# A change to a kernel

A Trainium2 kernel in raw Bass. Each change is traced through the code before it is run; then its result is given, and at the end why.

## The inputs

From the reference program:

~~~python
kernel_name = 'mk_decoder_preln_d1_seqx_r8_495d3c'
~~~

The reference program's inputs, by name, type and shape:

~~~text
x: float32 [4, 256, 256]
ctx_512: float32 [4, 256, 64]
L0_attn_Wqkv: float32 [768, 256]
L0_attn_Wout: float32 [256, 256]
L0_xattn_Wq: float32 [64, 64]
L0_xattn_Wk: float32 [64, 64]
L0_xattn_gamma_raw: float32 []
L0_ffn_gate_w: float32 [256, 64]
L0_ffn_bias: float32 [64]
L0_ffn_w_gate: float32 [64, 256, 96]
L0_ffn_w_up: float32 [64, 256, 96]
L0_ffn_w_down: float32 [64, 96, 256]
L0_ffn_ws_gate: float32 [256, 96]
L0_ffn_ws_up: float32 [256, 96]
L0_ffn_ws_down: float32 [96, 256]
~~~

## The kernel

This version passes the check below. Parts that the changes do not touch are left out, as marked.

~~~python
from contextlib import ExitStack
import numpy as np
import concourse.bass as bass
from concourse import mybir
F32 = mybir.dt.float32
BF16 = mybir.dt.bfloat16
I32 = mybir.dt.int32
ALU = mybir.AluOpType
ACT = mybir.ActivationFunctionType
AX = mybir.AxisListType.X
P = 128
B, S, E = 4, 256, 256
T = B * S
NT = T // P
TPB = S // P
H, D = 16, 16
# ... lines 17 to 19 left out
NE, KE, FF = 64, 6, 96
NG, KG = 8, 4
CAP = 2 * (2 * 128 * KE // NE)
CP = 64
# ... lines 24 to 30 left out
RA = 8
RP = 22
# ... lines 33 to 45 left out
EPS = 1e-5
NEG = -1e30
TERMS_Q = (0, 0, 0, 1, 1, 2)
TERMS_K = (0, 1, 2, 0, 1, 0)
KT = len(TERMS_Q) * D
HPC = P // D
STEPS = [(step[:-1] if step[0] not in "FGZ" else step[0], int(step[-1] if step[0] not in "FGZ" else step[1:])) for step in """
# ... lines 53 to 62 stand in the diff
AREAS = {"gen": [], "proj": [], "unit": [], "out": []}
# ... lines 64 to 73 stand in the diff
        AREAS["out"] += [(0, _b - 1), (1, _b - 1)]
    if _st[0] == "U":
        _n = int(_st[1])
        AREAS["unit"] += [(T_UNITS[_n], _b - 1)] * (_b >= 1) + [(S_UNITS[_n], _b)] * (_b < B)
# ... lines 78 to 83 stand in the diff
    slot_dram = nc.dram_tensor("slot_rows", [SLOTS, ROW], F32, kind="Internal").ap()
    z_dram = nc.dram_tensor("expert_rows", [T * 8, E], F32, kind="Internal").ap()
    with ExitStack() as ctx:
# ... lines 87 to 90 left out
        def sem(name):
            return ctx.enter_context(nc.semaphore(name))
        res = sb("res", [P, NT, E])
        rows = sb("rows", [P, NT, ROW])
        x3 = rows[:, :, 0:E]
        meta = rows[:, :, E:ROW].rearrange("p t (e v) -> p t e v", v=2)
        x3T = sb("x3T", [P, 2, T])
        adj = sb("adj", [P, NT, S])
        ring = sb("ring", [P, RA, 2, 2, 2, FF])
        ring_dn = sb("ring_dn", [P, RA, 2, E])
        identf = sb("identf", [P, P])
        identb = sb("identb", [P, P], BF16)
        tri = sb("tri", [P, P], BF16)
        ones = sb("ones", [P, P], BF16)
        gatew = sb("gatew", [P, 2, NE])
        wsgu = sb("wsgu", [P, 2, 2 * FF])
        wsdn = sb("wsdn", [FF, E])
        biasb = sb("biasb", [P, NE])
# ... lines 109 to 113 left out
        keep = sb("keep", [P, 4, NE])
        mv = sb("mv", [P, 3, TPB, 2])
        st6 = sb("st6", [P, TPB, 6])
        rstd = sb("rstd", [P, 3, TPB])
        srs = sb("srs", [P, TPB])
        gam = sb("gam", [P, 4])
        blank = sb("blank", [P, ROW])
        zero = blank[:, 0:E]
        cexp = sb("cexp", [P, 2])
        shift = sb("shift", [P, 3, TPB])
        grow = sb("grow", [P, TPB])
# ... lines 125 to 128 left out
        def cut(phase, *shape, dt=F32):
            n = int(np.prod(shape))
            words = n if dt != BF16 else (n + 1) // 2
            a = arena[:, at[phase]:at[phase] + words]
            at[phase] += words
            if dt != F32:
                a = a.bitcast(dt)
            names = "abcde"[:len(shape)]
            if len(shape) > 1:
                a = a.rearrange(f"p ({' '.join(names)}) -> p {' '.join(names)}",
                                **{k: v for k, v in zip(names[1:], shape[1:])})
            return a
        AT = "attention"
# ... lines 142 to 153 left out
        wo = cut(AT, 2, E)
        masks, masksT = cut(AT, P, dt=BF16), cut(AT, P, dt=BF16)
        sel = cut(AT, H, dt=BF16)
        late = ring[:, RA - 6:].rearrange("p r e c g f -> p (r e c g f)")[:, 0:H * S].bitcast(BF16).rearrange("p (a h s) -> p a h s", a=2, h=H)
# ... lines 158 to 167 left out
        onT = cut(AT, 2, S)
        rec = cut(AT, TPB, H)
        mix = otok
# ... lines 171 to 175 left out
        MO = "moe"
        score = cut(MO, NT, NE)
        sbias = cut(MO, NT, NE)
        hi1, lo1 = cut(MO, NT * NG, 4), cut(MO, NT * NG, 4)
        hi2, lo2, ta2, tb2 = (cut(MO, NT * NG, 2) for _ in range(4))
        hi3, lo3, ta3, tb3 = (cut(MO, NT * NG, 1) for _ in range(4))
        gsum = cut(MO, NT, 12)
# ... lines 183 to 189 stand in the diff
        eout = cut(MO, NT, NE + 2)
        selb = cut(MO, 2 * NT - 1, NE, dt=BF16)
        wsel = cut(MO, NT, NE)
        wsum = cut(MO, NT)
        kept = cut(MO, NT, NE)
        goal = cut(MO, NT, NE)
        rank = cut(MO, NT, NE)
# ... lines 197 to 217 left out
        unit = pb("unit", [P, 2, 1024])
        proj = pb("proj", [P, 1024])
        gen = pb("gen", [P, 512])
        outp = pb("outp", [P, 512])
# ... lines 222 to 236 left out
        full = {a: sem(f"{a}_full") for a in AREAS}
        free = {"gen": sem("gen_free"), "proj": sem("proj_free"), "out": sem("out_free"),
                "unit": [sem("unit_free0"), sem("unit_free1")]}
        ident_ready, pads_ready, const_ready, order_ready, pick_ready, moe_pads = (
            sem(n) for n in ("ident_ready", "pads_ready", "const_ready", "order_ready", "pick_ready", "moe_pads"))
# ... lines 242 to 247 stand in the diff
        x3_ready = sem("x3_ready")
        sel_ready, place_ready = sem("sel_ready"), sem("place_ready")
        sh_act = sem("sh_act")
        index_ready = sem("index_ready")
# ... lines 252 to 256 left out
        def filled(eng, area, name):
            eng.wait_ge(full[area], nth(area, name) + 1)
        def emptied(eng, area, name):
            n = nth(area, name)
            if area == "unit":
                eng.wait_ge(free["unit"][n % 2], n // 2 + 1)
            else:
                eng.wait_ge(free[area], n + 1)
        def unit_free(name):
            return free["unit"][nth("unit", name) % 2]
        def unit_at(name):
            return unit[:, nth("unit", name) % 2, :]
        def gate_up_weights(p):
            s = p % RP
            if s < RA:
                return ring[:, s].rearrange("p e c g f -> p e c (g f)")
            return ring2[:, s - RA, 0:8 * FF].rearrange("p (e c n) -> p e c n", e=2, c=2)
# ... lines 274 to 279 stand in the diff
            src = slot_dram[(2 * g + e) * PPG * CAP:(2 * g + e + 1) * PPG * CAP].rearrange("(s q) w -> s (q w)", q=PPG)
            eng.dma_start(xg[CP * e:CP * e + CAP, g % NX].rearrange("p q w -> p (q w)"), src).then_inc(slots_in[g % NX], 16)
        block = ctx.enter_context(nc.Block())
        @block.sync
        def _(sp):
# ... lines 285 to 299 left out
            def ring_fill(p):
                sp.dma_start(gate_up_weights(p).rearrange("p e c n -> p (e c n)"), w_gu[p]).then_inc(ring_in[p % RP], 16)
                sp.dma_start(down_weights(p)[0:FF].rearrange("p e n -> p (e n)"), w_dn[p]).then_inc(ring_in[p % RP], 16)
            def stack(b, j):
                sp.wait_ge((part0, part1, part2)[j], b + 1)
                for a, dst, terms in ((0, qst, TERMS_Q), (1, kst, TERMS_K)):
                    src = parts[b % 2][:, j, 2 * a:2 * a + 2, :].rearrange("p c s -> p (c s)")
                    for n, term in enumerate(terms):
# ... lines 308 to 314 stand in the diff
                        filled(sp, "unit", (T_UNITS[-1], b - 3))
                    for j in range(3):
                        stack(b, j)
                    if b == B - 1:
                        sp.wait_ge(zero_ready, 1)
                        sp.dma_start(slot_dram.rearrange("(a p) w -> p a w", p=P), blank[:, :].unsqueeze(1).broadcast_to((P, SLOTS // P, ROW))).then_inc(blank_out, 16)
# ... lines 321 to 333 stand in the diff
                slot_half(sp, g, 0)
            for p in range(NP - RP):
                sp.wait_ge(y_full, HOME[p] + 1)
# ... lines 337 to 354 left out
        def _(pe):
            mm = nc.tensor.matmul
            def claim(area, name):
                n = nth(area, name)
                if area == "unit":
                    if n >= 2:
                        pe.wait_ge(free["unit"][n % 2], n // 2)
                elif n >= 1:
                    pe.wait_ge(free[area], n)
# ... lines 364 to 465 left out
            def last_outputs(b):
# ... lines 467 to 478 stand in the diff
                for t in range(TPB):
                    for hg in range(4):
                        last = nc.tensor.transpose(proj[:, (4 * t + hg) * P:(4 * t + hg + 1) * P], oT[:, hg, t * P:(t + 1) * P], identf[:, :])
                last.then_inc(full["proj"], 1)
            def heads_by_dim(b):
                claim("gen", ("onT", b))
                emptied(pe, "proj", ("otok", b))
                for c in range(2):
                    for t in range(TPB):
# ... lines 488 to 516 stand in the diff
                for g in range(2):
# ... lines 518 to 520 left out
            def shared_out(n):
                area, to = (("unit", unit_at(("sd", 0))), ("proj", proj))[n]
                claim(area, ("sd", n))
                emptied(pe, "unit", ("sg", n))
                for j in range(4):
                    t = 4 * n + j
# ... lines 527 to 541 stand in the diff
            def tokens_in(n):
# ... lines 543 to 623 left out
        def _(sc):
            steps = [0]
            act_fn = nc.scalar.activation
            def link(ins):
                steps[0] += 1
                ins.then_inc(act_step, 1)
                sc.wait_ge(act_step, steps[0])
# ... lines 631 to 642 left out
            def gates(u):
                if u == 0:
                    sc.wait_ge(gamma_in, 16)
                    act_fn(gam[:, 1:2], gam[:, 0:1], ACT.Sigmoid).then_inc(gamma_sig, 1)
                act_fn(adj[:, 4 * u:4 * u + 4, :].rearrange("p t s -> p (t s)"), unit_at(("sim", u)), ACT.Sigmoid,
# ... lines 648 to 654 stand in the diff
            def rows_of(b):
                return res[:, TPB * b:TPB * b + TPB, :]
            def norm1(b):
                if b >= 2:
                    filled(sc, "gen", ("xnT", b - 2))
                spread(xn[:, b % 2], rows_of(b), "ln1", b).then_inc(xn_ready, 1)
# ... lines 661 to 671 stand in the diff
                nc.scalar.copy(xnT[:, b % 2].rearrange("p c s -> p (c s)"), gen[:, :]).then_inc(free["gen"], 1)
            def values(b):
# ... lines 674 to 712 left out
            def output_dims(b):
# ... lines 714 to 732 stand in the diff
                    run[stage](b)
# ... lines 734 to 764 left out
        def _(gp):
            steps = [0]
            def link(ins):
                steps[0] += 1
                ins.then_inc(pool_step, 1)
                gp.wait_ge(pool_step, steps[0])
# ... lines 771 to 775 left out
            gp.wait_ge(ident_ready, 1)
# ... lines 777 to 782 stand in the diff
                pool.tensor_scalar(nmean[:, :], mv[:, k, :, 0], -1.0, None, ALU.mult)
                link(pool.tensor_scalar(srs[:, :], mv[:, k, :, 1], EPS, None, ALU.add))
                link(pool.tensor_tensor(rstd[:, k, :], srs[:, :], cexp[:, 0:1].broadcast_to((P, TPB)), ALU.pow))
                if kind == "ln2":
                    link(pool.tensor_scalar(rstd[:, k, :], rstd[:, k, :], gam[:, 2:3], None, ALU.mult))
                    link(pool.tensor_scalar(grow[:, :], rstd[:, k, :], 1.0, None, ALU.add))
                pool.tensor_tensor(shift[:, k, :], nmean[:, :], rstd[:, k, :], ALU.mult).then_inc(norm_ready, 1)
                gp.wait_ge(norm_ready, n + 1)
# ... lines 791 to 847 left out
            def routing_constants(_):
# ... lines 849 to 852 left out
                link(pool.memset(gpick, NEG))
# ... lines 854 to 859 stand in the diff
            def place_rows(n):
                if n and len(placements) == NT * KE:
                    gp.wait_ge(blank_out, 16)
                for _ in range(min(n, len(placements))):
                    done = NT * KE - len(placements)
                    t, k = placements.pop(0)
                    if done < TPB * KE and done % 2 == 0 and 0 <= done // 2 - 1 < len(T_UNITS) - 1:
                        filled(gp, "unit", (T_UNITS[done // 2 - 1], B - 1))
                    gp.wait_ge(place_ready, [t0 <= t < t1 for t0, t1 in GROUPS].index(True) + 1)
# ... lines 869 to 875 stand in the diff
                    constants()
# ... lines 877 to 884 stand in the diff
            place_rows(TPB * KE)
            def scatter(p):
                gp.wait_ge(y_free, p + 1)
# ... lines 888 to 894 stand in the diff
                scatter(p)
        @block.vector
        def _(ve):
            steps = [0]
            v = nc.vector
            def mark(ins):
                steps[0] += 1
                ins.then_inc(dve_step, 1)
                return steps[0]
            def need(n):
                ve.wait_ge(dve_step, n)
            def link(ins):
                need(mark(ins))
# ... lines 908 to 941 left out
            def stats(kind, b, src):
                k = int(kind[2]) - 1
                if NORMS.index((kind, b)):
                    ve.wait_ge(var_ready, NORMS.index((kind, b)))
                ends = [mark(v.bn_stats(st6[:, t, :], src[:, t, :])) for t in range(TPB)]
                if kind == "ln1" and b:
                    ve.wait_ge(xn_ready, b)
                if kind == "ln3" and b:
                    ve.wait_ge(x3_ready, b)
                for t in range(TPB):
                    need(ends[t])
                    ins = v.bn_aggr(mv[:, k, t, :], st6[:, t, :])
                ins.then_inc(var_ready, 1)
# ... lines 955 to 962 left out
            def rows_of(b):
                return res[:, TPB * b:TPB * b + TPB, :]
            def adj_of(b):
                return adj[:, TPB * b:TPB * b + TPB, :]
# ... lines 967 to 980 left out
                v.tensor_tensor(qkc, pv, cosb.unsqueeze(1).broadcast_to((P, 4, S)), ALU.mult).then_inc(free["proj"], 1)
# ... lines 982 to 1003 left out
                    v.tensor_copy(nmT, genb[:, 0:S]).then_inc(free["gen"], 1)
            def maxima(i):
                def step(b):
                    if b == B:
                        return
                    key = S_UNITS[i]
                    _, t, u = key
                    n = P * (t + 1)
                    c = 1024 // n
                    filled(ve, "unit", (key, b))
                    v.tensor_reduce(nmax[:, t, c * u:c * u + c], unit_at((key, b)).rearrange("p (h k) -> p h k", k=n), axis=AX,
                                    op=ALU.max, negate=True).then_inc(unit_free((key, b)), 1)
                return step
            def shift_parts(b):
# ... lines 1018 to 1023 left out
                link(v.tensor_copy(nmp[:, :, 0:H], nmax))
                link(v.tensor_tensor(nmr, nmax, nmp[:, :, 0:H], ALU.subtract))
# ... lines 1026 to 1033 stand in the diff
                link(v.reciprocal(rec, ov[:, :, :, D]))
                if b >= 1:
# ... lines 1036 to 1054 stand in the diff
                ts = slice(t0, t1)
                gs = slice(t0 * NG, t1 * NG)
                if n == 0:
# ... lines 1058 to 1090 stand in the diff
                    yield
                need(done)
                done = mark(v.tensor_copy(gpick[:, ts, 0:KG], gtop[:, ts, 0:KG]))
                yield
                need(done)
                for t in range(t0, t1):
# ... lines 1097 to 1109 stand in the diff
                    yield
                need(done)
                done = mark(v.tensor_copy(epick[:, ts, 0:KE], etop[:, ts, 0:KE]))
# ... lines 1113 to 1126 left out
                done = mark(v.reduce_sum(wsum[:, ts], wsel[:, ts], axis=AX))
                yield
                need(done)
                done = mark(v.reciprocal(wsum[:, ts], wsum[:, ts]))
                yield
# ... lines 1132 to 1139 stand in the diff
                yield
# ... lines 1141 to 1153 stand in the diff
                v.tensor_scalar(place[:, ts], top8[:, ts], -1.0, float(FAR), ALU.mult, ALU.add).then_inc(place_ready, 1)
                yield
# ... lines 1156 to 1170 left out
                v.tensor_tensor(r, r, of, ALU.add).then_inc(free["proj"] if n else unit_free(("sd", 0)), 1)
# ... lines 1172 to 1194 left out
            def one_hot(q):
                v.tensor_scalar(hot[:, q, :], count, slot_token[:, q:q + 1], None, ALU.is_equal).then_inc(hot_ready, 1)
# ... lines 1197 to 1203 stand in the diff
                if stage == "G":
                    route_some(b)
# ... lines 1206 to 1267 left out
    return np.repeat(cos, HPC, axis=0), np.repeat(sin, HPC, axis=0)
def kernel(x, ctx_512, L0_attn_Wqkv, L0_attn_Wout, L0_xattn_Wq, L0_xattn_Wk, L0_xattn_gamma_raw, L0_ffn_gate_w, L0_ffn_bias,
# ... lines 1270 to 1278 left out
    ins = {
        "x": a(x).reshape(T, E),
        "cosT": cos, "sinT": sin,
        "ctxT": a(ctx_512).reshape(T, DC).T,
        "wxT": _np.stack([a(L0_xattn_Wq).T, a(L0_xattn_Wk).T]),
        "wqkvT": _np.concatenate([w.reshape(HPC, 2, D, E).transpose(1, 2, 0, 3).reshape(E, E) for w in wqk] + [a(L0_attn_Wqkv)[2 * E:]]).T,
# ... lines 1285 to 1295 left out
    for name, arr in ins.items():
        arr = _np.ascontiguousarray(arr)
        arrays[f"in_{name}"] = arr
        args.append(nc.dram_tensor(f"in_{name}", arr.shape, _mybir.dt.from_np(arr.dtype), kind="ExternalInput").ap())
    args.append(nc.dram_tensor("out_0", (T, E), _mybir.dt.float32, kind="ExternalOutput").ap())
# ... lines 1301 to 1303 left out
~~~

## The check

Each version is built for the chip and then run in the instruction-level simulator with its race detector on. The run must end, and the outputs must be finite and agree with the reference within bounds. A version can fail by a data race, a semaphore race, a deadlock, NaN or inf, wrong values, a read of memory that it has not written, or a refusal by the build. The simulator fills memory that was never written with NaN and refuses most reads of bytes that still belong to an earlier tile.

## Change 1, to the kernel above

~~~diff
--- before.py
+++ after.py
@@ -53,10 +53,10 @@
     A1a0 X00 X10 A1b0 X20 A1a1 F12 A1c0 A2a0 X21 A1b1 A2b0 F4 A1c1 A2c0 F8 X30 A2d0 MT0 A1a2 A2a1 F4 A1d0 F12 X31 A1b2
     A2b1 A1a3 A1d1 F5 U00 U10 F4 A2c1 F2 U20 U30 A2d1 A1c2 A2a2 U40 R0 F4 A2b2 U50 F1 A2c2 A1d2 A1b3 MS0 F5 A2d2 F7 MT1
     F11 A1c3 U01 D1a0 A2a3 U11 ME0 F3 U21 F7 U31 F1 D1a1 U41 F6 U51 F5 MS1 A2b3 A1d3 A2c3 ME1 F1 MT2 F5 D1b0 D1c0 U02 F7
-    D1d0 U12 A2d3 D1e0 U22 F5 U32 D20 U42 F1 D1a2 U52 F1 MS2 V0 F1 ME2 MT3 D1b1 F5 D1c1 D3a0 F6 D3b0 G9 U03 D1d1 G7 U13
-    F1 D1e1 G7 U23 G4 U33 D21 U43 Z2 F1 G5 Z1 G2 P0 U53 MS3 G5 D3a1 ME3 MT4 D1b2 F4 D3b1 Z3 D1c2 R1 G1 U04 F3 G13 Z1 D1d2
-    F1 Z3 U14 G2 U24 F3 D1e2 Z3 G16 U34 G5 F5 P1 U44 D22 U54 ME4 D1b3 G5 D1a3 Z1 D3a2 F1 D1c3 Z5 G5 D1d3 F2 Z4 F1 G2 D1e3
-    F1 Z2 F1 D3b2 G1 R2 Z1 G48 F1 D23 Z1 P2 Z5 D3a3 F1 D3b3 Z4 F1 R3 MS4 G1
+    D1d0 U12 A2d3 D1e0 U22 F5 U32 D20 U42 F1 D1a2 U52 F1 MS2 V0 F1 ME2 MT3 D1b1 F5 D1c1 N0 D3a0 F6 D3b0 H0 F4 U03 D1d1 F3 U13
+    F1 D1e1 F3 U23 G6 U33 D21 U43 G8 F1 U53 MS3 P0 G12 N1 D3a1 ME3 MT4 D1b2 F4 D3b1 Z2 H1 Z1 D1c2 F2 U04 F5 D1d2 F2 U14 F2
+    U24 F3 D1e2 Z2 R1 G14 U34 D22 Z4 F2 U44 G4 F2 U54 P1 ME4 N2 G4 Z3 D1b3 D3a2 F2 D1c3 D1a3 G4 D1d3 D3b2 R2 D1e3 Z4 G4 D23 Z4 G6 N3 G15 P2
+    D3a3 G4 D3b3 G8 Z4 R3 MS4
 """.split()]
 S_UNITS = [("S", 0, 0), ("S", 0, 1), ("S", 1, 0), ("S", 1, 1), ("S", 1, 2), ("S", 1, 3)]
 T_UNITS = [("T", 1, 0), ("T", 0, 0), ("T", 0, 1), ("T", 1, 1), ("T", 0, 2), ("T", 0, 3)]
@@ -64,10 +64,13 @@
 USES = {"A1b": ("gen", "xnT"), "A1d": ("gen", "v"), "D1a": ("gen", "aT"), "D1d": ("gen", "onT"), "D1e": ("gen", "att"),
         "D3a": ("gen", "x3T"), "D3b": ("gen", "lg"), "X0": ("proj", "QT"), "X1": ("unit", "KT"), "X2": ("unit", "sim"), "A1c": ("proj", "qk"), "D1b": ("proj", "otok"),
         "P": ("gen", "pos")}
+BESIDE = (("D3b", B - 2), ("D3b", B - 1))
+UNIT = (("D1a", B - 1), ("P", 1), ("P", 2))
+LATE = B - 2
 NORMS = []
 for _st, _b in STEPS:
     if _st in USES:
-        AREAS[USES[_st][0]].append((USES[_st][1], _b))
+        AREAS["out" if (_st, _b) in BESIDE else "unit" if (_st, _b) in UNIT else "proj" if (_st, _b) == ("D1e", B - 1) else USES[_st][0]].append((USES[_st][1], _b))
     NORMS += {"A1a": [("ln1", _b)], "D1e": [("ln2", _b)], "D2": [("ln3", _b)]}.get(_st, [])
     if _st == "MT" and _b >= 1:
         AREAS["gen"] += [("mT", _b - 1)]
@@ -78,6 +81,7 @@
 AREAS["unit"] += [("sg", 0), ("sg", 1), ("sd", 0)]
 AREAS["gen"] += [("pos", NG2 - 1)]
 AREAS["proj"] += [("sd", 1)]
+LOGITS = [("out" if ("D3b", n) in BESIDE else "gen", ("lg", n)) for n in range(B)]
 def nth(area, name):
     return AREAS[area].index(name)
 def decoder_kernel(nc, x, cosT, sinT, ctxT, wxT, wqkvT, woT, gamma, gate_w, bias, w_gu, w_dn, ws_gu, ws_dn, out):
@@ -183,7 +187,8 @@
         gtop = cut(MO, NT, 8)
         gpick = cut(MO, NT, 8)
         gout = cut(MO, NT, 12)
-        gpen = cut(MO, NT, NG)
+        twice = cut(MO, TPB, NG, 12)
+        pairs = cut(MO, TPB, NG, 4, 8)
         cand = cut(MO, NT, NE + 2)
         etop = cut(MO, NT, 8)
         epick = cut(MO, NT, 8)
@@ -242,6 +247,8 @@
         zero_ready, ones_ready = sem("zero_ready"), sem("ones_ready")
         gamma_sig, gamma_ready, vaug_ready = sem("gamma_sig"), sem("gamma_ready"), sem("vaug_ready")
         var_ready, norm_ready, spread_ready = sem("var_ready"), sem("norm_ready"), sem("spread_ready")
+        norm_late, x3_last, att_half, mix_scaled = sem("norm_late"), sem("x3_last"), sem("att_half"), sem("mix_scaled")
+        var_late, root_ready, group_ready = sem("var_late"), sem("root_ready"), sem("group_ready")
         xn_ready, shuffled, sin_done, roped, part0, rest_ready, part1, part2 = (
             sem(n) for n in ("xn_ready", "shuffled", "sin_done", "roped", "part0", "rest_ready", "part1", "part2"))
         shift_ready, sim_first, sim_ready, adj_row = (sem(n) for n in ("shift_ready", "sim_first", "sim_ready", "adj_row"))
@@ -274,6 +281,25 @@
         def down_weights(p):
             s = p % RP
             return ring_dn[:, s] if s < RA else ring2[:, s - RA, 8 * FF:].rearrange("p (e n) -> p e n", e=2)
+        def x3_made(eng, b):
+            if b < B - 1:
+                eng.wait_ge(x3_ready, b + 1)
+            else:
+                eng.wait_ge(x3_last, 1)
+        def normed(eng, kind, b):
+            n = NORMS.index((kind, b)) + 1
+            if kind != "ln1" and b >= LATE:
+                eng.wait_ge(norm_late, n - NORMS.index(("ln2", LATE)))
+            else:
+                eng.wait_ge(norm_ready, n)
+        def positions_at(n):
+            if ("P", n) in UNIT:
+                return "unit", unit_at(("pos", n))[:, 0:TPB * NE], unit_free(("pos", n))
+            return "gen", gen[:, 0:TPB * NE], free["gen"]
+        def attention_area(b):
+            return "proj" if b == B - 1 else "gen"
+        def attention_at(b, t):
+            return proj[:, 512 * t:512 * t + E] if b == B - 1 else gen[:, t * E:(t + 1) * E]
         def probs_at(key):
             return prob[:, T_UNITS.index(key), :]
         def slot_half(eng, g, e):
@@ -308,7 +334,9 @@
                         if term == j:
                             to = dst[b % 3][n * D:(n + 1) * D].rearrange("p (g c) s -> p g (c s)", c=2)
                             sp.dma_start(to, src).then_inc(stack_in[b], 16)
-            later = {("A2d", 1): range(0, 1), ("A2d", 2): range(1, RA - 6), ("D3a", 1): range(RA - 6, RA + 5), ("D3a", 3): range(RA + 5, RP)}
+            def fills(*pairs):
+                for p in pairs:
+                    ring_fill(p)
             for stage, b in STEPS:
                 if stage == "A2d":
                     if b >= 3:
@@ -321,13 +349,21 @@
                         zv = z_dram.rearrange("(t p k) n -> t p k n", p=P, k=8)
                         for t in range(NT):
                             sp.dma_start(zv[t, :, 0:KE, :], zero[:, :].unsqueeze(1).broadcast_to((P, KE, E))).then_inc(z_zeroed, 16)
-                if (stage, b) == ("D3a", 1):
+                if (stage, b) in (("A2d", 1), ("A2d", 2)):
+                    ring_fill(b - 1)
+                if (stage, b) == ("U5", 2):
+                    filled(sp, "unit", (T_UNITS[-1], 1))
+                    fills(RA, RA + 1, RA + 2)
+                if (stage, b) == ("U5", 3):
                     filled(sp, "unit", (T_UNITS[-1], 2))
+                    fills(*range(RA - 6, RA))
+                if (stage, b) == ("D1b", 3):
+                    filled(sp, "out", (1, 3))
                     sp.wait_ge(adj_row, B)
-                if (stage, b) == ("D3a", B - 1):
-                    filled(sp, "gen", ("att", B - 1))
-                for p in later.get((stage, b), ()):
-                    ring_fill(p)
+                    fills(RA + 3, RA + 4, *range(RA + 6, RP))
+                if (stage, b) == ("D1e", 3):
+                    filled(sp, "proj", ("att", B - 1))
+                    fills(RA + 5)
             for k in range(KE):
                 sp.wait_ge(placed[k], 16 * NT)
             for g in range(NX):
@@ -467,12 +503,13 @@
                 if b >= 1:
                     pv(b - 1, 3)
             def adjacency_turned(b):
-                claim("gen", ("aT", b))
+                area, to = ("unit", unit_at(("aT", b))) if b == B - 1 else ("gen", gen)
+                claim(area, ("aT", b))
                 pe.wait_ge(adj_row, b + 1)
                 for i in range(TPB):
                     for j in range(TPB):
-                        last = nc.tensor.transpose(gen[:, i * S + j * P:i * S + (j + 1) * P], adj[:, TPB * b + j, i * P:(i + 1) * P], identf[:, :])
-                last.then_inc(full["gen"], 1)
+                        last = nc.tensor.transpose(to[:, i * S + j * P:i * S + (j + 1) * P], adj[:, TPB * b + j, i * P:(i + 1) * P], identf[:, :])
+                last.then_inc(full[area], 1)
             def heads_by_token(b):
                 claim("proj", ("otok", b))
                 emptied(pe, "out", (1, b))
@@ -488,29 +525,33 @@
                         last = nc.tensor.transpose(gen[:, (2 * c + t) * P:(2 * c + t + 1) * P], otok[:, t, c * P:(c + 1) * P], identf[:, :])
                 last.then_inc(full["gen"], 1)
             def project_out(b):
-                claim("gen", ("att", b))
+                claim(attention_area(b), ("att", b))
                 emptied(pe, "gen", ("onT", b))
                 pe.wait_ge(wo_in, 16)
                 for t in range(TPB):
+                    to = attention_at(b, t)
                     for c in range(2):
-                        last = mm(gen[:, t * E:(t + 1) * E], onT[:, c, t * P:(t + 1) * P], wo[:, c, :], start=(c == 0), stop=(c == 1))
-                last.then_inc(full["gen"], 1)
+                        last = mm(to, onT[:, c, t * P:(t + 1) * P], wo[:, c, :], start=(c == 0), stop=(c == 1))
+                    if b == B - 1 and t == 0:
+                        last.then_inc(att_half, 1)
+                last.then_inc(full[attention_area(b)], 1)
             def transpose_x3(b):
                 claim("gen", ("x3T", b))
-                pe.wait_ge(x3_ready, b + 1)
+                x3_made(pe, b)
                 for c in range(2):
                     for t in range(TPB):
                         last = nc.tensor.transpose(gen[:, (2 * c + t) * P:(2 * c + t + 1) * P], x3[:, TPB * b + t, c * P:(c + 1) * P], identf[:, :])
                 last.then_inc(full["gen"], 1)
             def router(b):
-                claim("gen", ("lg", b))
+                area, to = LOGITS[b][0], outp if ("D3b", b) in BESIDE else gen
+                claim(*LOGITS[b])
                 emptied(pe, "gen", ("x3T", b))
                 pe.wait_ge(moe_in, 64)
                 for t in range(TPB):
                     for c in range(2):
                         g = TPB * b + t
-                        last = mm(gen[:, t * NE:(t + 1) * NE], x3T[:, c, g * P:(g + 1) * P], gatew[:, c, :], start=(c == 0), stop=(c == 1))
-                last.then_inc(full["gen"], 1)
+                        last = mm(to[:, t * NE:(t + 1) * NE], x3T[:, c, g * P:(g + 1) * P], gatew[:, c, :], start=(c == 0), stop=(c == 1))
+                last.then_inc(full[area], 1)
             def shared_in(n):
                 claim("unit", ("sg", n))
                 emptied(pe, "gen", ("x3T", 2 * n + 1))
@@ -527,15 +568,16 @@
                     last = mm(to[:, j * E:(j + 1) * E], hsh[0:FF, t * P:(t + 1) * P], wsdn[:, :], start=True, stop=True)
                 last.then_inc(full[area], 1)
             def positions(n):
-                claim("gen", ("pos", n))
+                area, to, _ = positions_at(n)
+                claim(area, ("pos", n))
                 pe.wait_ge(sel_ready, n + 1)
                 pe.wait_ge(order_ready, 1)
                 pe.wait_ge(pick_ready, 1)
                 sf = selb.rearrange("p t e -> p (t e)")
                 t0, t1 = GROUPS[n]
                 for j in range(t1):
-                    last = mm(gen[:, t0 * NE:t1 * NE], ones[:, :] if j else tri[:, :], sf[:, (NT - 1 - j + t0) * NE:(NT - 1 - j + t1) * NE], start=(j == 0), stop=(j == t1 - 1))
-                last.then_inc(full["gen"], 1)
+                    last = mm(to, ones[:, :] if j else tri[:, :], sf[:, (NT - 1 - j + t0) * NE:(NT - 1 - j + t1) * NE], start=(j == 0), stop=(j == t1 - 1))
+                last.then_inc(full[area], 1)
             def keep_clock(n, area=proj):
                 for _ in range(n):
                     mm(area[:, 0:384], ones[:, :], ones[:, :].unsqueeze(1).broadcast_to((P, 3, P)), start=True, stop=True)
@@ -648,7 +690,7 @@
                        scale=1.0 / (HC * (DC // HC) ** 0.5)).then_inc(unit_free(("sim", u)), 1)
             def spread(dst, src, kind, b):
                 k = int(kind[2]) - 1
-                sc.wait_ge(norm_ready, NORMS.index((kind, b)) + 1)
+                normed(sc, kind, b)
                 for t in range(TPB):
                     ins = act_fn(dst[:, t, :], src[:, t, :], ACT.Identity, bias=shift[:, k, t:t + 1], scale=rstd[:, k, t:t + 1])
                 return ins
@@ -661,11 +703,20 @@
             def mixing(b):
                 if b == 0:
                     sc.wait_ge(gamma_ready, 1)
-                sc.wait_ge(norm_ready, NORMS.index(("ln2", b)) + 1)
+                if b == B - 1:
+                    filled(sc, "gen", ("onT", b))
+                    emptied(sc, "unit", ("aT", b))
+                    sc.wait_ge(spread_ready, b)
+                    for t in range(TPB):
+                        act_fn(mix[:, t, :], adj[:, TPB * b + t, :], ACT.Copy, scale=gam[:, 3:4]).then_inc(mix_scaled, 1)
+                    return
+                normed(sc, "ln2", b)
                 for t in range(TPB):
                     ins = act_fn(mix[:, t, :], adj[:, TPB * b + t, :], ACT.Identity, bias=shift[:, 1, t:t + 1], scale=gam[:, 3:4])
                 ins.then_inc(spread_ready, 1)
             def moe_input(b):
+                if b == B - 1:
+                    return
                 spread(x3[:, TPB * b:TPB * b + TPB, :], rows_of(b), "ln3", b).then_inc(x3_ready, 1)
             def norm_dims(b):
                 filled(sc, "gen", ("xnT", b))
@@ -714,19 +765,19 @@
                 filled(sc, "gen", ("onT", b))
                 nc.scalar.copy(onT.rearrange("p c s -> p (c s)"), gen[:, :]).then_inc(free["gen"], 1)
             def x3_dims(b):
-                moe_input(b)
                 filled(sc, "gen", ("x3T", b))
                 nc.scalar.copy(x3T[:, :, b * S:(b + 1) * S], gen[:, :].rearrange("p (c s) -> p c s", c=2)).then_inc(free["gen"], 1)
             def scores(b):
                 if b == 0:
                     filled(sc, "gen", ("v", B - 1))
-                filled(sc, "gen", ("lg", b))
-                act_fn(score[:, TPB * b:TPB * b + TPB, :], gen[:, 0:TPB * NE].rearrange("p (t e) -> p t e", t=TPB), ACT.Sigmoid).then_inc(free["gen"], 1)
+                area, of = LOGITS[b][0], outp if ("D3b", b) in BESIDE else gen
+                filled(sc, *LOGITS[b])
+                act_fn(score[:, TPB * b:TPB * b + TPB, :], of[:, 0:TPB * NE].rearrange("p (t e) -> p t e", t=TPB), ACT.Sigmoid).then_inc(free[area], 1)
             def shared_silu(n):
                 filled(sc, "unit", ("sg", n))
                 act_fn(ssh[0:FF, n * 512:(n + 1) * 512], unit_at(("sg", n))[0:FF, 0:512], ACT.Silu).then_inc(sh_act, 1)
             run = {"X0": lambda b: copy_queries(), "X2": similarity, "X3": gates,
-                   "A1a": norm1, "D2": mixing, "A1b": norm_dims, "A1d": values, "A2b": first_part, "A2d": second_part, "ME": last_outputs,
+                   "A1a": norm1, "D2": mixing, "N": moe_input, "A1b": norm_dims, "A1d": values, "A2b": first_part, "A2d": second_part, "ME": last_outputs,
                    "D1d": output_dims, "D3a": x3_dims, "D3b": scores, **{f"U{n}": exponentials(n) for n in range(6)}}
             for stage, b in STEPS:
                 if stage in run:
@@ -777,6 +828,12 @@
             def inverse_root(kind, b):
                 n = NORMS.index((kind, b))
                 k = int(kind[2]) - 1
+                if kind != "ln1" and b >= LATE:
+                    late = n - NORMS.index(("ln2", LATE))
+                    gp.wait_ge(var_late, late + 1)
+                    gp.wait_ge({"ln2": spread_ready, "ln3": x3_ready}[kind], b)
+                    pool.tensor_tensor(rstd[:, k, :], srs[:, :], cexp[:, 0:1].broadcast_to((P, TPB)), ALU.pow).then_inc(root_ready, 1)
+                    return
                 gp.wait_ge(var_ready, n + 1)
                 if b >= 1:
                     gp.wait_ge({"ln1": xn_ready, "ln2": spread_ready, "ln3": x3_ready}[kind], b)
@@ -854,6 +911,18 @@
                 link(pool.memset(epick, 3 * NEG))
                 link(pool.memset(cand[:, :, NE:], 3 * NEG))
                 pool.memset(selb[:, 0:NT - 1, :], 0.0).then_inc(pick_ready, 1)
+            def group_sums(n):
+                ts = slice(TPB * n, TPB * n + TPB)
+                emptied(gp, *LOGITS[n])
+                if n >= 1:
+                    gp.wait_ge(place_ready, n)
+                g8 = score[:, ts].rearrange("p t (g j) -> p t g j", g=NG)
+                b8 = biasb[:, :].rearrange("p (g j) -> p g j", g=NG).unsqueeze(1).broadcast_to((P, TPB, NG, NE // NG))
+                pool.tensor_tensor(twice[:, :, :, 0:8], g8, b8, ALU.add)
+                link(pool.tensor_tensor(twice[:, :, :, 8:12], g8[:, :, :, 0:4], b8[:, :, :, 0:4], ALU.add))
+                for k in range(4):
+                    end = pool.tensor_tensor(pairs[:, :, :, k, :], twice[:, :, :, 0:8], twice[:, :, :, k + 1:k + 9], ALU.add)
+                end.then_inc(group_ready, 1)
             last_slot = gp.to_reg(SLOTS - 1)
             last_row = gp.to_reg(T * 8 - 1)
             placements = [(t, k) for t in range(NT) for k in range(KE)]
@@ -869,7 +938,7 @@
                     pool.indirect_dma_start(out=slot_dram, out_offset=bass.IndirectOffsetOnAxis(ap=place[:, t, k:k + 1], axis=0),
                                             in_=rows[:, t, :], in_offset=None, bounds_check=last_slot,
                                             oob_is_err=False).then_inc(placed[k], 16)
-            run = {"V": routing_constants, "Z": lambda n: place_rows(min(n, len(placements) - TPB * KE)), "A1a": lambda b: inverse_root("ln1", b), "A2a": times_sin, "A2b": rope_sum, "A2c": first_rest, "A2d": third_part,
+            run = {"H": group_sums, "V": routing_constants, "Z": lambda n: place_rows(min(n, len(placements) - TPB * KE)), "A1a": lambda b: inverse_root("ln1", b), "A2a": times_sin, "A2b": rope_sum, "A2c": first_rest, "A2d": third_part,
                    "D1e": lambda b: inverse_root("ln2", b), "D2": lambda b: inverse_root("ln3", b)}
             for stage, b in STEPS:
                 if (stage, b) == ("X0", 0):
@@ -877,8 +946,8 @@
                 if stage in run:
                     run[stage](b)
             place_rows(NT * KE - TPB * KE - (NT * KE - len(placements)))
-            gp.wait_ge(x3_ready, B)
-            filled(gp, "gen", ("att", B - 1))
+            gp.wait_ge(x3_last, 1)
+            filled(gp, "proj", ("att", B - 1))
             link(pool.memset(xgT, 0.0))
             link(pool.memset(rowi, FAR))
             pool.memset(wslot, 0.0).then_inc(moe_pads, 1)
@@ -888,7 +957,7 @@
                 pool.indirect_dma_start(out=z_dram, out_offset=bass.IndirectOffsetOnAxis(ap=rowi[:, p:p + 1], axis=0),
                                         in_=yrow[:, p % NY, :], in_offset=None, bounds_check=last_row,
                                         oob_is_err=False).then_inc(scattered[p % NY], 16)
-            gp.wait_ge(spread_ready, B)
+            gp.wait_ge(mix_scaled, TPB)
             pool.iota(count, pattern=[[1, T]], base=0, channel_multiplier=0, allow_small_or_imprecise_dtypes=True).then_inc(count_ready, 1)
             gp.wait_ge(z_zeroed, 16 * NT)
             for p in range(NS):
@@ -1026,8 +1095,9 @@
                 link(v.tensor_copy(nmp[:, :, H:2 * H], nmr))
                 v.tensor_tensor(nmp[:, :, 2 * H:3 * H], nmr, nmp[:, :, H:2 * H], ALU.subtract).then_inc(shift_ready, 1)
             def add_transposed(b):
-                filled(ve, "gen", ("aT", b))
-                v.tensor_tensor(adj_of(b), adj_of(b), gen[:, :].rearrange("p (t e) -> p t e", t=TPB), ALU.add).then_inc(free["gen"], 1)
+                area, of, done = ("unit", unit_at(("aT", b))[:, 0:512], unit_free(("aT", b))) if b == B - 1 else ("gen", gen[:, :], free["gen"])
+                filled(ve, area, ("aT", b))
+                v.tensor_tensor(adj_of(b), adj_of(b), of.rearrange("p (t e) -> p t e", t=TPB), ALU.add).then_inc(done, 1)
             def head_average(b):
                 filled(ve, "proj", ("otok", b))
                 ov = proj[:, :].rearrange("p (t h d) -> p t h d", t=TPB, d=32)
@@ -1036,19 +1106,88 @@
                     filled(ve, "gen", ("onT", b - 1))
                 v.tensor_tensor(otok.rearrange("p t (h d) -> p t h d", d=D), ov[:, :, :, 0:D],
                                 rec.unsqueeze(3).broadcast_to((P, TPB, H, D)), ALU.mult).then_inc(free["proj"], 1)
+            def variance_shifted(kind, b):
+                n = NORMS.index((kind, b))
+                k = int(kind[2]) - 1
+                ve.wait_ge(var_ready, n + 1)
+                if (kind, b) == ("ln2", LATE):
+                    ve.wait_ge(norm_ready, n)
+                v.tensor_scalar(srs[:, :], mv[:, k, :, 1], EPS, None, ALU.add).then_inc(var_late, 1)
+            def inverse_root(kind, b):
+                n = NORMS.index((kind, b)) - NORMS.index(("ln2", LATE))
+                k = int(kind[2]) - 1
+                ve.wait_ge(root_ready, n + 1)
+                if kind == "ln3":
+                    ve.wait_ge(x3_ready, b)
+                elif b == LATE:
+                    ve.wait_ge(spread_ready, b)
+                if kind == "ln2":
+                    need(mark(v.tensor_scalar(rstd[:, k, :], rstd[:, k, :], gam[:, 2:3], None, ALU.mult)))
+                    mark(v.tensor_scalar(grow[:, :], rstd[:, k, :], 1.0, None, ALU.add))
+                v.scalar_tensor_tensor(shift[:, k, :], mv[:, k, :, 0], -1.0, rstd[:, k, :], ALU.mult, ALU.mult).then_inc(norm_late, 1)
+                normed(ve, kind, b)
             def attention_residual(b):
-                filled(ve, "gen", ("att", b))
-                v.tensor_tensor(rows_of(b), rows_of(b), gen[:, :].rearrange("p (t e) -> p t e", t=TPB), ALU.add).then_inc(free["gen"], 1)
-                emptied(ve, "gen", ("att", b))
-                stats("ln2", b, rows_of(b))
+                if b < B - 1:
+                    filled(ve, "gen", ("att", b))
+                    v.tensor_tensor(rows_of(b), rows_of(b), gen[:, :].rearrange("p (t e) -> p t e", t=TPB), ALU.add).then_inc(free["gen"], 1)
+                    emptied(ve, "gen", ("att", b))
+                    stats("ln2", b, rows_of(b))
+                else:
+                    ve.wait_ge(var_ready, NORMS.index(("ln2", b)))
+                    ends = []
+                    for t in range(TPB):
+                        if t == 0:
+                            ve.wait_ge(att_half, 1)
+                        else:
+                            filled(ve, "proj", ("att", b))
+                        r = res[:, TPB * b + t, :]
+                        sum_ = v.tensor_tensor(r, r, attention_at(b, t), ALU.add)
+                        if t == 0:
+                            need(mark(sum_))
+                        else:
+                            sum_.then_inc(free["proj"], 1)
+                            emptied(ve, "proj", ("att", b))
+                        ends.append(mark(v.bn_stats(st6[:, t, :], r)))
+                    for t in range(TPB):
+                        need(ends[t])
+                        ins = v.bn_aggr(mv[:, 1, t, :], st6[:, t, :])
+                    ins.then_inc(var_ready, 1)
+                if b >= LATE:
+                    variance_shifted("ln2", b)
             def mixing(b):
-                ve.wait_ge(norm_ready, NORMS.index(("ln2", b)) + 1)
-                ve.wait_ge(spread_ready, b + 1)
+                if b >= LATE:
+                    inverse_root("ln2", b)
+                normed(ve, "ln2", b)
+                if b < B - 1:
+                    ve.wait_ge(spread_ready, b + 1)
+                    for t in range(TPB):
+                        r = res[:, TPB * b + t, :]
+                        end = mark(v.scalar_tensor_tensor(r, r, grow[:, t:t + 1], mix[:, t, :], ALU.mult, ALU.add))
+                    need(end)
+                else:
+                    ends = []
+                    for t in range(TPB):
+                        r = res[:, TPB * b + t, :]
+                        ends.append(mark(v.tensor_scalar(r, r, grow[:, t:t + 1], shift[:, 1, t:t + 1], ALU.mult, ALU.add)))
+                    for t in range(TPB):
+                        r = res[:, TPB * b + t, :]
+                        ve.wait_ge(mix_scaled, t + 1)
+                        need(ends[t])
+                        end = mark(v.tensor_tensor(r, r, mix[:, t, :], ALU.add))
+                    need(end)
+                stats("ln3", b, rows_of(b))
+                if b >= LATE:
+                    variance_shifted("ln3", b)
+            def moe_input(b):
+                if b >= LATE:
+                    inverse_root("ln3", b)
+                if b < B - 1:
+                    return
                 for t in range(TPB):
-                    r = res[:, TPB * b + t, :]
-                    end = mark(v.scalar_tensor_tensor(r, r, grow[:, t:t + 1], mix[:, t, :], ALU.mult, ALU.add))
-                need(end)
-                stats("ln3", b, rows_of(b))
+                    ins = v.tensor_scalar(x3[:, TPB * b + t, :], res[:, TPB * b + t, :], rstd[:, 2, t:t + 1], shift[:, 2, t:t + 1], ALU.mult, ALU.add)
+                    if t < TPB - 1:
+                        mark(ins)
+                ins.then_inc(x3_last, 1)
             def routing(n):
                 t0, t1 = GROUPS[n]
                 nt = t1 - t0
@@ -1058,33 +1197,40 @@
                     ve.wait_ge(stack_in[B - 1], 16 * 2 * len(TERMS_Q))
                     filled(ve, "gen", ("v", B - 1))
                     ve.wait_ge(pick_ready, 1)
-                emptied(ve, "gen", ("lg", (t1 - 1) // TPB))
-                done = mark(v.tensor_tensor(sbias[:, ts], score[:, ts], biasb[:, :].unsqueeze(1).broadcast_to((P, nt, NE)), ALU.add))
-                yield
-                g8 = sbias[:, ts].rearrange("p t (g j) -> p (t g) j", j=NE // NG)
-                need(done)
-                hi = mark(v.tensor_tensor(hi1[:, gs], g8[:, :, 0:4], g8[:, :, 4:8], ALU.max))
-                yield
-                lo = mark(v.tensor_tensor(lo1[:, gs], g8[:, :, 0:4], g8[:, :, 4:8], ALU.min))
-                yield
-                for h, l, ho, lw, ta, tb, w in ((hi1, lo1, hi2, lo2, ta2, tb2, 2), (hi2, lo2, hi3, lo3, ta3, tb3, 1)):
-                    h, l, ho, lw, ta, tb = (a[:, gs] for a in (h, l, ho, lw, ta, tb))
-                    need(hi)
-                    hi_next = mark(v.tensor_tensor(ho, h[:, :, 0:w], h[:, :, w:2 * w], ALU.max))
+                if n < LATE:
+                    ve.wait_ge(group_ready, n + 1)
+                    biased = twice[:, :, :, 0:8]
+                    done = mark(v.tensor_reduce(gsum[:, ts, 0:NG], pairs.rearrange("p t g k j -> p t g (k j)"), axis=AX, op=ALU.max))
                     yield
-                    v.tensor_tensor(ta, h[:, :, 0:w], h[:, :, w:2 * w], ALU.min)
+                else:
+                    emptied(ve, *LOGITS[n])
+                    done = mark(v.tensor_tensor(sbias[:, ts], score[:, ts], biasb[:, :].unsqueeze(1).broadcast_to((P, nt, NE)), ALU.add))
                     yield
+                    g8 = sbias[:, ts].rearrange("p t (g j) -> p (t g) j", j=NE // NG)
+                    need(done)
+                    hi = mark(v.tensor_tensor(hi1[:, gs], g8[:, :, 0:4], g8[:, :, 4:8], ALU.max))
+                    yield
+                    lo = mark(v.tensor_tensor(lo1[:, gs], g8[:, :, 0:4], g8[:, :, 4:8], ALU.min))
+                    yield
+                    for h, l, ho, lw, ta, tb, w in ((hi1, lo1, hi2, lo2, ta2, tb2, 2), (hi2, lo2, hi3, lo3, ta3, tb3, 1)):
+                        h, l, ho, lw, ta, tb = (a[:, gs] for a in (h, l, ho, lw, ta, tb))
+                        need(hi)
+                        hi_next = mark(v.tensor_tensor(ho, h[:, :, 0:w], h[:, :, w:2 * w], ALU.max))
+                        yield
+                        v.tensor_tensor(ta, h[:, :, 0:w], h[:, :, w:2 * w], ALU.min)
+                        yield
+                        need(lo)
+                        both = mark(v.tensor_tensor(tb, l[:, :, 0:w], l[:, :, w:2 * w], ALU.max))
+                        yield
+                        need(both)
+                        lo = mark(v.tensor_tensor(lw, ta, tb, ALU.max))
+                        hi = hi_next
+                        yield
+                    tg = lambda a: a[:, gs].rearrange("p (t g) o -> p t (g o)", t=nt)
                     need(lo)
-                    both = mark(v.tensor_tensor(tb, l[:, :, 0:w], l[:, :, w:2 * w], ALU.max))
+                    done = mark(v.tensor_tensor(gsum[:, ts, 0:NG], tg(hi3), tg(lo3), ALU.add))
                     yield
-                    need(both)
-                    lo = mark(v.tensor_tensor(lw, ta, tb, ALU.max))
-                    hi = hi_next
-                    yield
-                tg = lambda a: a[:, gs].rearrange("p (t g) o -> p t (g o)", t=nt)
-                need(lo)
-                done = mark(v.tensor_tensor(gsum[:, ts, 0:NG], tg(hi3), tg(lo3), ALU.add))
-                yield
+                    biased = sbias[:, ts].rearrange("p t (g j) -> p t g j", g=NG)
                 need(done)
                 for t in range(t0, t1):
                     done = mark(v.max(gtop[:, t, :], gsum[:, t, 0:NG]))
@@ -1097,13 +1243,11 @@
                     done = mark(v.match_replace(gout[:, t, :], gpick[:, t, :], gsum[:, t, :], -NEG))
                     yield
                 need(done)
-                done = mark(v.tensor_scalar(gpen[:, ts], gout[:, ts, 0:NG], -NEG / 10, NEG, ALU.is_lt, ALU.mult))
-                yield
-                need(done)
-                done = mark(v.tensor_tensor(cand[:, ts, 0:NE].rearrange("p t (g j) -> p t g j", g=NG),
-                                            sbias[:, ts].rearrange("p t (g j) -> p t g j", g=NG),
-                                            gpen[:, ts].unsqueeze(3).broadcast_to((P, nt, NG, NE // NG)), ALU.add))
-                yield
+                for t in range(nt):
+                    done = mark(v.scalar_tensor_tensor(cand[:, t0 + t, 0:NE].rearrange("p (g j) -> p g j", g=NG),
+                                                       gout[:, t0 + t, 0:NG].unsqueeze(2).broadcast_to((P, NG, NE // NG)), -NEG / 10,
+                                                       biased[:, t], ALU.subtract, ALU.min))
+                    yield
                 need(done)
                 for t in range(t0, t1):
                     done = mark(v.max(etop[:, t, :], cand[:, t, 0:NE]))
@@ -1132,8 +1276,9 @@
                 need(done)
                 v.scalar_tensor_tensor(meta[:, ts, :, 0], wsel[:, ts], SCALE, wsum[:, ts].unsqueeze(2).broadcast_to((P, nt, NE)), ALU.mult, ALU.mult)
                 yield
-                filled(ve, "gen", ("pos", n))
-                taken = gen[:, t0 * NE:t1 * NE].rearrange("p (t e) -> p t e", t=nt)
+                area, of, read = positions_at(n)
+                filled(ve, area, ("pos", n))
+                taken = of.rearrange("p (t e) -> p t e", t=nt)
                 held = mark(v.scalar_tensor_tensor(kept[:, ts], taken, float(CAP), chosen, ALU.is_lt, ALU.mult))
                 yield
                 aim = mark(v.scalar_tensor_tensor(goal[:, ts], taken, -float(PPG), ebase[:, :].unsqueeze(1).broadcast_to((P, nt, NE)), ALU.mult, ALU.add))
@@ -1141,13 +1286,13 @@
                 need(aim)
                 done = mark(v.tensor_tensor(goal[:, ts], goal[:, ts], kept[:, ts], ALU.mult))
                 yield
-                v.tensor_tensor_scan(fl(rank[:, ts]), fl(keep[:, 0:nt, :]), fl(kept[:, ts]), 0.0, ALU.mult, ALU.add).then_inc(free["gen"], 1)
+                v.tensor_tensor_scan(fl(rank[:, ts]), fl(keep[:, 0:nt, :]), fl(kept[:, ts]), 0.0, ALU.mult, ALU.add).then_inc(read, 1)
                 yield
                 need(done)
                 for t in range(t0, t1):
                     done = mark(v.max(top8[:, t, :], goal[:, t, :]))
                     yield
-                emptied(ve, "gen", ("pos", n))
+                emptied(ve, area, ("pos", n))
                 v.tensor_tensor(meta[:, ts, :, 1], rank[:, ts], tok8[:, ts].unsqueeze(2).broadcast_to((P, nt, NE)), ALU.add)
                 yield
                 need(done)
@@ -1197,7 +1342,7 @@
             pads()
             run = {"X1": lambda b: copy_keys(), "A1a": norm1_stats, "A2a": rope_products, "A2b": rope_sum, "A2c": first_rest, "A2d": third_part,
                    "MT": shifts_turned, "MS": shift_parts, "D1a": add_transposed, "D1c": head_average, "D1e": attention_residual,
-                   "D2": mixing, "R": route_next, **{f"U{n}": maxima(n) for n in range(6)}}
+                   "D2": mixing, "N": moe_input, "R": route_next, **{f"U{n}": maxima(n) for n in range(6)}}
             for stage, b in STEPS:
                 if stage == "F":
                     fill(b)
~~~

### Trace

1. The hunks, in order.
   - STEPS: new stages N and H, moved P, Z, R, G.
   - Areas: lg 2 and 3 go to `outp`; aT 3, pos 1 and pos 2 to `unit`; att 3 to `proj`; `LOGITS` added.
   - Arena: `gpen` goes, `twice` and `pairs` come.
   - Seven semaphores, and the helpers `x3_made`, `normed`, `positions_at`, `attention_area`, `attention_at`.
   - Sync queue: ring fills regrouped.
   - PE: the same products with new targets, plus `att_half`.
   - Scalar: `moe_input` at N, `mixing(3)` writes only `gam*adj`.
   - Pool: shorter late `inverse_root`, `group_sums`, new tail waits.
   - Vector: late norm arithmetic, x3 of batch 3, shorter group scoring, one-op penalty.

2. Norm counts. In step order `NORMS` is ln1 0..3 at indices 0..3, then ln2/ln3 of b=0 at 4,5, of b=1 at 6,7, of b=2 at 8,9, of b=3 at 10,11. `normed` gives `norm_late` 9-8=1 for ln2 2, then 2, 3, 4. The vector increments at D22, N2, D23, N3, the same order. Pool's `norm_ready` stops at 8, and `variance_shifted("ln2",2)` waits for exactly 8, so Pool's last own use of `srs` is over.

3. Is `srs` overwritten while Pool reads it for `pow`? Writes come at D1e2, D22, D1e3, D23. Each is preceded on the vector queue by `ve.wait_ge(root_ready, n + 1)` for the previous one (D22, N2, D23). Closed. `mv[:,1]` at b=3 was last read by the D22 shift, and `normed(ve, ...)` waited for it. `st6` at b=3 is guarded by `var_ready` 10, the end of ln3 2.

4. `shift` and `rstd` against scalar readers. For ln2 2, `spread_ready` >= 2 covers `mixing(1)`. For ln2 3, the vector passed `spread_ready` >= 3 in `mixing(2)`, and Pool waits for 3 itself. For ln3, `x3_ready` >= b is met by N(b-1), which precedes D2b for b=1,2,3. Totals are now `spread_ready` 3 and `x3_ready` 3; every printed wait asks for at most 3, and the two waits for B are replaced by `x3_last` and `mix_scaled`.

5. `mixing(3)`: the vector forms `r*grow + shift`, waits `mix_scaled` t+1 and `ends[t]`, then adds `mix`. That equals the former `r*grow + (gam*adj + shift)`. Does scalar write `mix` (which is `otok`) too early? `filled(sc, "gen", ("onT", 3))` means PE has read `otok`, and `otok` of b=3 was written by the vector after its D22 reads. `emptied(sc, "unit", ("aT", 3))` orders the read of `adj`. Copy with a per-partition scale matches the Trainium skill's ScalarE page, where each ACTIVATE takes scale as an immediate or a pointer. A builder limit on Copy is not shown.

6. att 3: t=0 writes `proj[:, 0:256]`, t=1 writes `proj[:, 512:768]`. 512 fp32 is one bank, so the vector reads bank 0 while PE writes bank 1; the Trainium skill's PSUM page finds different banks clean. `att_half` rises once, `full["proj"]` once, `free["proj"]` once after t=1. `keep_clock` defaults to `proj`; its calls are left out. A call after `x3_made(pe, 3)` is safe against att 3, because `x3_last` follows both reads. A call between D1e3 and P2 would be a race, but no printed line places one.

7. Unit indices: KT, sim 0, sim 1, then 6+36+6 unit entries fill 0..50. So pos1=51, aT3=52, pos2=53, sg0=54, sg1=55, sd0=56. pos2 claims after pos1 is freed by the scan (`then_inc(read, 1)`); sg0 waits for aT3, sg1 for pos2. PE's step calls for `shared_in` are left out; appended last, they need to follow P2.

8. Routing step count. Groups 0 and 1: reduce 1, max 2, gpick 1, replace 2, cand 2, max 2, epick 1 = 11, then left-out steps up to `sel_ready`. G6+G8=14 precede P0 and G12 follows, 26 in all. Group 1 has 14+4, P1, 4+4, again 26. Group 2 has 4+6+15=25, P2, 4+8, total 37 = 26+11, matching the eleven extra yields. The budgets are consistent.

9. Pool blocking. Z2 and H1 wait `place_ready` 1, which needs P0; P0 and the vector's G12 come earlier and need nothing from Pool's later steps. Z1 has done=2 and waits for the T unit of U04, which PE reaches without Pool. Later done=4,6,8,10 ask for U14, U24, U34, U44, each earlier than its Z or on a queue not held by Pool. Z4 after D1e3 starts at done=12 and needs `place_ready` 2, from group 1, whose 26 steps precede R2. So D23 on Pool is reached and N3 gets `root_ready` 4. No cycle.

10. `group_sums`. The first add is unlinked, but the linked second add follows it. Does n=1 overwrite `twice` early? `gp.wait_ge(place_ready, 1)` follows all group 0 reads. Slices k+1:k+9 reach 4:12 at k=3, inside 12. Distances 1..4 modulo 8 cover every unordered pair, so the max is the sum of the two largest. `group_ready` 1 and 2 are set at H0 and H1, before the first G and R1. All operands are in SBUF.

11. Penalty: `(gout - 1e29) min biased`. A picked group has `gout`=1e30, giving 9e29, so `biased` survives. An unpicked one gives -1e29, below any score. `biased[:, t]` is local in both branches and [P,8,8] like the output. The later replacement threshold is left out; -1e29 still lies far from both scores and the 3*NEG pad.

12. lg 2 and 3 in `outp`: PE claims "out", scalar frees "out", the vector waits for `LOGITS[2]` to be emptied at the first `G` step behind R2, after D3b2. The unit pos and `gen` pos widths are both 128. `x3` of batch 3: the last op increments `x3_last` and PE waits through `x3_made`.

13. Arena and ring. `twice` 192 + `pairs` 512 - `gpen` 64 = 640 words more, 2560 bytes; arena size and the attention neighbours are left out, so no sum can be formed. Pool writes there after V0 and after lg 0 is emptied. Fills cover slots 0, 1, 8-10, 2-7, 11, 12, 14-21, 13: all 22 once. What `ring2` overlays is left out. The printed waits name the last PE users (`T_UNITS[-1]`, `out` (1,3), att 3), and none waits on the sync queue's later work.

14. Weighing. No printed line yields a certain failure. Among the open risks are the overlays of `ring2` and the arena, and `keep_clock` against att 3. The riskiest new access that is visible is the late reuse of `srs` between vector and Pool, closed by `ve.wait_ge(root_ready, n + 1)`. The forecast is a pass.

Verdict before the run: it passes the check (chance of passing: 71 in 100).

### Result

The version passed the check. It also gave the right result on a Trainium2 chip.

## Why change 1 passed

A near version deadlocked:

~~~text
DeadlockException: Deadlock detected!
simulate(): machine quiescent with 6 timeline(s) still parked — deadlock:
  Core 0: PE waits for ACT, ACT waits for PE.
  Core 0: PE is stuck at I-1198 (EventSemaphore, just before kernel.py:543): gen_free (Sem179) is 20 and must be >= 21. ACT I-2169 (TensorCopy, kernel.py:769) would add 1, but ACT is stuck at it; 9 more instructions would add to it.
  Core 0: ACT is stuck at I-2169 (TensorCopy, kernel.py:769): gen_full (Sem175) is 21 and must be >= 22. PE I-1202 (Matmult, kernel.py:543) would add 1, but comes 4 instructions after I-1198, where PE is stuck; 8 more instructions would add to it.
[cut]
~~~

From that version to this one:

~~~diff
--- before.py
+++ after.py
@@ -55,5 +55,5 @@
     F11 A1c3 U01 D1a0 A2a3 U11 ME0 F3 U21 F7 U31 F1 D1a1 U41 F6 U51 F5 MS1 A2b3 A1d3 A2c3 ME1 F1 MT2 F5 D1b0 D1c0 U02 F7
     D1d0 U12 A2d3 D1e0 U22 F5 U32 D20 U42 F1 D1a2 U52 F1 MS2 V0 F1 ME2 MT3 D1b1 F5 D1c1 N0 D3a0 F6 D3b0 H0 F4 U03 D1d1 F3 U13
-    F1 D1e1 F3 U23 G6 U33 D21 U43 G8 F1 U53 MS3 P0 N1 D3a1 ME3 MT4 D1b2 F4 G8 D3b1 Z2 H1 Z1 D1c2 F2 U04 F5 D1d2 F2 U14 F2
+    F1 D1e1 F3 U23 G6 U33 D21 U43 G8 F1 U53 MS3 P0 G12 N1 D3a1 ME3 MT4 D1b2 F4 D3b1 Z2 H1 Z1 D1c2 F2 U04 F5 D1d2 F2 U14 F2
     U24 F3 D1e2 Z2 R1 G14 U34 D22 Z4 F2 U44 G4 F2 U54 P1 ME4 N2 G4 Z3 D1b3 D3a2 F2 D1c3 D1a3 G4 D1d3 D3b2 R2 D1e3 Z4 G4 D23 Z4 G6 N3 G15 P2
     D3a3 G4 D3b3 G8 Z4 R3 MS4
~~~

The change's easiest place to break is the position of `G12` in `STEPS`. Each engine walks the same list, and `gen` passes on only when its last reader increments `gen_free`. Counting `gen` entries from 0, `("pos", 0)` is 20, `("x3T", 1)` is 21 and `("mT", 3)` is 22. PE's claim for 21 needs `gen_free` >= 21, so it needs the vector's `tensor_tensor_scan(...).then_inc(read, 1)` on `pos` 0.

By printed yields alone that scan is at least the 17th step of `routing(0)`. `G6` and `G8` give only 14 before `P0`. The passing order puts `G12` directly behind `P0`, before `MT4`.

The near version had `G8` after `MT4`. The vector's `MT4` reads `("mT", 3)`, so it needs `gen_full` >= 23. PE was stuck with `gen_free` at 20, needing 21, and ACT with `gen_full` at 21, needing 22: the copy in `x3_dims(1)`. The message names only PE and ACT; the vector, likely one of the six parked timelines, held the missing increment behind `MT4`. This rule comes from the code, and the message's numbers match it.

The trace in hindsight. The forecast was right, but its reasons miss the main risk. Step 8 came closest: its 14 steps before `P0` and `G12` after recount correctly, as do 26 and 37. It only balanced totals and never asked which `gen` reader must run before `MT4`. Step 9 traced cycles through Pool only, and step 14 named `srs` as riskiest. The pass shows no fault in the simulator for the overlays of `ring2` and the arena, `keep_clock` against att 3, and the Copy scale. Steps 6, 7 and 13 left points on left-out lines; step 11 leaned on an unseen threshold.

To carry over. When a change reorders a step list shared by several engines, index each use of a single-buffered area and check that its last reader runs, on its own queue, before that queue waits for any later use of the area. Matching step totals do not show this.
